# A change to a kernel

A Trainium2 kernel in raw Bass. Each change is traced through the code before it is run; then its result is given, and at the end why.

## The inputs

From the reference program:

~~~python
kernel_name = 'mk_seq_postln_d2_jaxref_r8_2346e7'
~~~

The reference program's inputs, by name, type and shape:

~~~text
L0_attn_x: float32 [4, 512, 128]
L0_attn_A_log: float32 [1, 1, 64]
L0_attn_Dmat: float32 [64, 128]
L0_attn_W_in: float32 [256, 128]
L0_attn_b_in: float32 [256]
L0_attn_W_xp: float32 [64, 128]
L0_attn_b_xp: float32 [64]
L0_attn_W_out: float32 [128, 128]
L0_attn_b_out: float32 [128]
L0_attn_gamma: float32 [128]
L0_attn_beta: float32 [128]
L0_ffn_gate_w: float32 [64, 128]
L0_ffn_gate_bias: float32 [64]
L0_ffn_Wg: float32 [64, 88, 128]
L0_ffn_Wu: float32 [64, 88, 128]
L0_ffn_Wd: float32 [64, 128, 88]
L0_ffn_Sg: float32 [176, 128]
L0_ffn_Su: float32 [176, 128]
L0_ffn_Sd: float32 [128, 176]
L1_attn_Wq: float32 [128, 128]
L1_attn_bq: float32 [128]
L1_attn_Wk: float32 [128, 128]
L1_attn_bk: float32 [128]
L1_attn_Wv: float32 [128, 128]
L1_attn_bv: float32 [128]
L1_attn_Wo: float32 [128, 128]
L1_attn_bo: float32 [128]
L1_ffn_k0: bool [256, 512]
L1_ffn_k1: bool [512, 512]
L1_ffn_k2: bool [512, 128]
L1_ffn_s0: float32 []
L1_ffn_s1: float32 []
L1_ffn_s2: float32 []
~~~

## The kernel

This version passes the check below. Parts that the changes do not touch are left out, as marked.

~~~python
from contextlib import ExitStack
import concourse.bass as bass
from concourse import mybir
P = 128
ALU = mybir.AluOpType
ACT = mybir.ActivationFunctionType
F32 = mybir.dt.float32
BF16 = mybir.dt.bfloat16
U8 = mybir.dt.uint8
U32 = mybir.dt.uint32
I32 = mybir.dt.int32
AX_X = mybir.AxisListType.X
EPS = 1e-5
ROUTED_SCALE = 2.5
HEADS = 16
GROUPS = 8
GROUPS_KEPT = 4
TOP_K = 8
def build(nc, x, a_log, dmat, w_in, b_in, w_xp, b_xp, w_out, b_out, gamma, beta,
          gate_w, gate_bias, w_gu, w_d, w_sh, w_shd, w_qkv, b_qk, b_v, w_o, b_o, k0, k1, k2, s012, ident, out):
    B, L, M = x.shape
    T = B * L
    NT = T // P
    TB = L // P
# ... lines 25 to 28 left out
    I = I2 // 2
    KI = 96
    TILES = (NT * 3 // 8, NT - NT * 3 // 8)
    FIRST = (0, TILES[0])
    BODY = 16
    BLOCKS = [-(-(n * P * TOP_K + E * (P - 1)) // (P * BODY)) * BODY for n in TILES]
# ... lines 35 to 37 left out
    COLS = [-(-n // P) for n in BLOCKS]
    HT = NT // 2
    AHEAD = 8
    HD = M // HEADS
    HG = 4
# ... lines 43 to 54 stand in the diff
        def sb(name, shape, dt=F32):
            return ctx.enter_context(nc.sbuf_tensor(name, shape, dt))
        def sem(name):
            return ctx.enter_context(nc.semaphore(name))
        xt = sb("xt", [P, NT, M])
        xT = sb("xT", [P, T])
        tmp = sb("tmp", [P, NT, M])
        xb = sb("xb", [P, NT, M])
        big = sb("big", [P, 4, T])
        zT, xpT = big[:, 0].rearrange("p (b l) -> p b l", b=B), big[:, 1].rearrange("p (b l) -> p b l", b=B)
        uT = big[:, 2, 0:T // 2].rearrange("p (b l) -> p b l", b=B // 2)
        hT = big[:, 2, T // 2:T].rearrange("p (b l) -> p b l", b=B // 2)
        ysT = big[:, 3].rearrange("p (l b) -> p l b", b=B)
# ... lines 68 to 93 left out
        before = sb("before", [P, GROUPS, GROUPS])
        keep = sb("keep", [P, NT, E])
        places = sb("places", [P, 3, E * NT], BF16)
        selb, incb, exb = ([places[:, i, E * FIRST[f]:E * (FIRST[f] + TILES[f])].rearrange("p (e t) -> p e t", t=TILES[f])
                            for f in range(2)] for i in range(3))
        keep2 = [sb(f"keep2{f}", [P, E, TILES[f]], BF16) for f in range(2)]
        tri, onesb = sb("tri", [P, P], BF16), sb("onesb", [P, P], BF16)
        ones_e = sb("ones_e", [P, E])
        nblk, endb, baserow = sb("nblk", [P, E]), sb("endb", [P, E]), sb("baserow", [P, E])
        thr = sb("thr", [P, TILES[1]])
# ... lines 104 to 107 left out
        dst = sb("dst", [P, NT, TOP_K])
        idx = sb("idx", [P, NT, TOP_K], U32)
        wk = sb("wk", [P, NT, TOP_K])
        wsum = sb("wsum", [P, TOP_K])
# ... lines 112 to 127 left out
        SH = 2 * HEADS
        half = SH * L // 2
        qst = arena[:, 0:half].bitcast(BF16).rearrange("p (h n) -> p h n", h=SH)
        kst = arena[:, half:2 * half].bitcast(BF16).rearrange("p (h n) -> p h n", h=SH)
        assert 2 * half + 3 * TOP_K * M <= E * (I2 + M)
        xin = big[:, 0].rearrange("p (q j m) -> p q j m", q=4, m=M)
# ... lines 134 to 139 stand in the diff
        ering = big[:, 2:4].rearrange("p a (s n) -> p (a s) n", n=L)
        kf = arena[:, 2 * half:2 * half + 3 * TOP_K * M].bitcast(BF16)
        w0 = kf[:, 0:F]
        w1 = kf[:, F:F + FC * F].rearrange("p (c n) -> p c n", c=FC)
        w2 = kf[:, F + FC * F:F + FC * F + FC * M].rearrange("p (c n) -> p c n", c=FC)
        mlp = arena[:, 0:2 * half].bitcast(BF16)
        assert 3 * NP * T <= 2 * half * 2 and FC * L == T
        xp = mlp[:, 0:NP * T].rearrange("p (c n) -> p c n", c=NP)
        h1, h2 = (mlp[:, NP * T * a:NP * T * (a + 1)].rearrange("p (c k n) -> p c k n", c=NP, k=FC) for a in (1, 2))
        hid, rest = (big[:, a].rearrange("p (c n) -> p c n", c=FC) for a in (0, 2))
        qf, qr, oT = (t[:].rearrange("p t e -> p (t e)").rearrange("p (o n) -> p o n", o=2) for t in (sc, ra, ch))
        parts = places[:].rearrange("p a n -> p (a n)").rearrange("p (o c n) -> p o c n", o=2, c=NP)
        vs = keep[:].rearrange("p t e -> p (t e)").rearrange("p (k m h c) -> p k m h c", k=2, m=TB, h=HG)
        mx = sb("mx", [P, 2, HG * TB])
        mr = sb("mr", [P, 2, HG * TB])
        mp = sb("mp", [P, 2, P // (HG * TB), HG * TB], BF16)
        zeros = sb("zeros", [P, 4 * M])
        mT = sb("mT", [NP * HG * TB, 2, P], BF16)
        rc = sb("rc", [P, TB, HG])
        def banks_of(f):
            banks = -(-E * TILES[f] // 512)
# ... lines 161 to 172 stand in the diff
        s_idb, s_const, s_decay = sem("s_idb"), sem("s_const"), sem("s_decay")
        s_st, s_rstd, s_v, s_p, s_xn = sem("s_st"), sem("s_rstd"), sem("s_v"), sem("s_p"), sem("s_xn")
        s_tr, s_trs = sem("s_tr"), sem("s_trs")
        s_xz, s_xzs, s_u, s_h = sem("s_xz"), sem("s_xzs"), sem("s_u"), sem("s_h")
        s_y, s_ys, s_yo, s_xb = sem("s_y"), sem("s_ys"), sem("s_yo"), sem("s_xb")
        s_lg, s_lgs = sem("s_lg"), sem("s_lgs")
# ... lines 179 to 193 stand in the diff
        s2_ready, exp_ready, pv_done = sem("s2_ready"), sem("exp_ready"), sem("pv_done")
        vs_ready, o_evac, o_turn, o_norm = sem("vs_ready"), sem("o_evac"), sem("o_turn"), sem("o_norm")
        rc_done, s_vs = sem("rc_done"), sem("s_vs")
        s_pr, s_kf, s_f, s_fs, s_out, s_r = sem("s_pr"), sem("s_kf"), sem("s_f"), sem("s_fs"), sem("s_out"), sem("s_r")
# ... lines 198 to 228 stand in the diff
            for q in range(B):
                sp.dma_start(xt[:, TB * q:TB * q + TB, :], x.rearrange(tiled, p=P)[:, TB * q:TB * q + TB, :]).then_inc(s_x[q], 16)
            for dst, src in ((w_in_s[:], w_in), (w_xp_s[:], w_xp), (dmat_s[0:S], dmat), (dmat_s[S:2 * S], dmat),
                             (w_out_s[:], w_out), (gamma_s[:], gamma), (beta_s[:], beta), (b_in_s[:], b_in),
                             (b_xp_s[0:S], b_xp), (b_xp_s[S:2 * S], b_xp), (decay[0:S], a_log), (decay[S:2 * S], a_log),
                             (gate_s[:], gate_w), (bias_row[:], gate_bias.broadcast_to([P, E])),
                             (rows[:, 0], b_out.broadcast_to([P, M]))):
                sp.dma_start(dst, src).then_inc(s_w, 16)
            def clear_rows(f):
                sp.dma_start(xd[f].rearrange("(p b c) m -> p b (c m)", p=P, c=4),
                             zeros[:].unsqueeze(1).broadcast_to([P, BLOCKS[f] // 4, 4 * M])).then_inc(s_zero[f], 16)
# ... lines 240 to 245 left out
            sp.dma_start(wshd_s[I:KI].rearrange("p a m -> p (a m)"), zeros[I:KI, 0:2 * M]).then_inc(s_we, 16)
            sp.dma_start(arena[I:KI, E * I2:E * (I2 + M)].rearrange("p (a n) -> p a n", n=4 * M),
                         zeros[I:KI].unsqueeze(1).broadcast_to([KI - I, E // 4, 4 * M])).then_inc(s_we, 16)
            clear_rows(1)
            for dst, src in ((rows[:, 1], b_v.broadcast_to([P, M])), (rows[:, 2], b_o.broadcast_to([P, M])),
                             (w_qkv_s[:], w_qkv), (w_o_s[:], w_o), (b_qk_s[:], b_qk), (s_row[:], s012.broadcast_to([P, 3])),
# ... lines 252 to 257 stand in the diff
                    at, n = AHEAD + f * BLOCKS[0] + P * c, min(P, BLOCKS[f] - P * c)
                    sp.dma_start(tab[0:1, at:at + n], eid[0:n, f * COLS[0] + c:f * COLS[0] + c + 1]).then_inc(s_tab, 16)
            sp.wait_ge(s_sc[0], 16 * TILES[0] * TOP_K)
            xq, oq = ([a.rearrange("(q j p) m -> p q j m", j=4, p=P) for a in d] for d in (xd, od))
            QUADS = [n // 4 for n in BLOCKS]
            def quads(q, done, src, dst, store):
                for r in range(4):
                    if src is not None:
                        sp.wait_ge(xt_ready, done * 2 + (2 * r + 2))
                        sp.dma_start(xin[:, r], src[:, bass.ds(q + r, 1)].rearrange("p a j m -> p (a j) m")).then_inc(ld[r], 16)
# ... lines 268 to 273 left out
                quads(q + 4, q, xq[0], oq[0], q)
            sp.wait_ge(s_sc[1], 16 * TILES[1] * TOP_K)
            quads(0, QUADS[0] - 4, xq[1], oq[0], QUADS[0] - 4)
            with sp.Fori(0, BODIES[1] - 1) as j:
                q = sp.snap(j * 4)
# ... lines 279 to 313 stand in the diff
            sp.wait_ge(s_out, 16 * B)
            sp.wait_ge(s_we, 16 * 6)
            sp.wait_ge(s_wa, 16 * 9)
        @block.gpsimd
        def _(pool):
# ... lines 319 to 323 left out
            def rstd_of(k):
                pool.wait_ge(s_st, k + 1)
                q = k % B
                r = rstd[:, TB * q:TB * q + TB]
                own(pool.tensor_scalar(r, mv[:, TB * q:TB * q + TB, 1], EPS, None, ALU.add))
                pool.tensor_tensor(r, r, minus_half[:], ALU.pow).then_inc(s_rstd, 1)
            own(pool.memset(minus_half[:], -0.5))
            own(pool.memset(zeros[:], 0.0))
# ... lines 332 to 334 left out
            for q in range(B):
                rstd_of(q)
            own(pool.tensor_tensor(xb[:], xt[:], xt[:], ALU.add))
            pool.wait_ge(s_w, 16 * 15)
            pool.tensor_tensor(xb[:], xb[:], rows[:, 0:1].broadcast_to([P, NT, M]), ALU.add).then_inc(s_xb, 1)
# ... lines 340 to 348 left out
            own(pool.memset(onesb[:], 1.0))
            own(pool.memset(ones_e[:], 1.0))
            own(pool.memset(tab[:], 0))
            own(pool.iota(thr[:], [[P, TILES[1]]], base=0, channel_multiplier=0, allow_small_or_imprecise_dtypes=True))
# ... lines 353 to 356 left out
            pool.sem_inc(s_const, 1)
            for q in range(B, 2 * B):
                rstd_of(q)
            for f in range(2):
# ... lines 361 to 363 left out
                for t in range(FIRST[f], FIRST[f] + TILES[f]):
                    for k in range(TOP_K):
                        pool.indirect_dma_start(out=xd[f], out_offset=bass.IndirectOffsetOnAxis(ap=idx[:, t, k:k + 1], axis=0),
                                                in_=xt[:, t], in_offset=None).then_inc(s_sc[f], 16)
            own(pool.memset(vs, 0.0))
            own(pool.memset(vs[:, :, :, :, HD:HD + 1], 1.0))
            pool.sem_inc(s_vs, 1)
            def bring(f, t, slot, landed):
                for k in range(TOP_K):
# ... lines 373 to 376 left out
            for t in range(TILES[0]):
                if t >= 4:
                    pool.wait_ge(comb, TOP_K * (t - 3))
                bring(0, t, gb[:, t % 4], g_in[t % 4])
                pool.wait_ge(g_in[t % 4], 16 * TOP_K * (t // 4 + 1))
                pool.sem_inc(rows_back, 1)
            rstd_of(2 * B)
            for r in range(4):
# ... lines 385 to 407 stand in the diff
            lower = xbT[:].rearrange("p u a m -> p (u a m)")
            upper = hmT[:].rearrange("p u a m -> p (u a m)")
            own(pool.tensor_scalar(upper, kb[:, 0], 2.0, None, ALU.mult))
            own(pool.tensor_scalar(lower, kb[:, 1], 2.0, None, ALU.mult))
# ... lines 412 to 415 left out
            qk_parts(3)
            pool.wait_ge(s_xn, 3 * B)
            pool.tensor_tensor(xb[:], xt[:], rows[:, 2:3].broadcast_to([P, NT, M]), ALU.add).then_inc(s_xb, 1)
            for q in range(3 * B, 5 * B):
                rstd_of(q)
        @block.scalar
        def _(act):
# ... lines 423 to 431 left out
            for b in range(B):
                turned(b, xT[:, L * b:L * b + L], scale=gamma_s[:], bias=beta_s[:])
            for o, (dst, f) in enumerate(((xpT, ACT.Silu), (zT, ACT.Sigmoid))):
# ... lines 435 to 437 left out
            for a in range(2):
                for b in range(2 * a, 2 * a + 2):
                    turned(B + b, xT[:, L * b:L * b + L])
# ... lines 441 to 450 left out
            def act_pair(s, u, earlier=0):
                static = isinstance(s, int)
# ... lines 453 to 475 left out
            def turn_in(b, bank):
                act.wait_ge(s_tr, 2 * B + b + 1)
                act.activation(xT[:, L * b:L * b + L], ps[:, bank, :], ACT.Identity).then_inc(s_trs, 1)
            def qk_in(b, o, bank):
# ... lines 480 to 486 stand in the diff
            for b in range(2):
                turn_in(b, 4 * b)
                for o in range(2):
                    qk_in(b, o, 4 + o)
            def stage_values(i, k):
                act.activation(vs[:, k, :, :, 0:HD], vt[:, bass.ds(i, 1)].rearrange("p a m (h d) -> p (a m) h d", h=HG),
                               ACT.Copy).then_inc(vs_ready, 1)
            def exps(i, mt):
                for h in range(HG):
                    act.wait_ge(s2_ready, HG * TB * i + (HG * mt + h + 1))
                    if h == 0:
                        act.wait_ge(pv_done, TB * i + (mt + 1))
                    act.activation(ering[:, HG * (mt % 2) + h], ps[:, 4 + h % 2, :], ACT.Exp, scale=SCALE).then_inc(exp_ready, 1)
            def act_group(i, k):
                for mt in range(1, TB):
                    exps(i, mt)
                    if mt == 1 and (not isinstance(i, int) or i + 1 < NGR):
                        stage_values(i + 1, 1 - k)
                    if isinstance(i, int) and mt == 2 and i in TURN_IN:
                        turn_in(TURN_IN[i], 7)
                    if isinstance(i, int) and mt >= 2 and i in QK_IN:
                        qk_in(QK_IN[i], mt - 2, 7)
                if not isinstance(i, int) or i + 1 < NGR:
                    exps(i + 1, 0)
                act.wait_ge(pv_done, TB * i + (TB + 2))
                if not isinstance(i, int) or i >= 2:
                    act.wait_ge(o_turn, i - 1)
                act.activation(oT[:, k], ps[:, 6, :], ACT.Copy).then_inc(o_evac, 1)
# ... lines 515 to 523 stand in the diff
            with act.Fori(HEAD_GROUPS // 2, NGR // 2 - 1) as j:
                i = act.snap(j * 2)
                act_group(i, 0)
                act_group(i + 1, 1)
            act_group(NGR - 2, 0)
            act_group(NGR - 1, 1)
            for b in range(B):
                turned(3 * B + b, xT[:, L * b:L * b + L])
            def mlp_input(b):
                act.wait_ge(s_tr, 4 * B + b + 1)
                act.activation(xp[:, 0, L * b:L * b + L], ps[:, 4 + b, :], ACT.Copy)
                act.activation(xT[:, L * b:L * b + L], ps[:, 4 + b, :], ACT.Copy).then_inc(s_trs, 1)
# ... lines 536 to 562 left out
        def _(v):
# ... lines 564 to 568 left out
            def stats(src, q):
                for t in range(TB * q, TB * q + TB):
                    ins = v.bn_stats(st[:, t], src[:, t])
                own(ins)
                for t in range(TB * q, TB * q + TB):
                    ins = v.bn_aggr(mv[:, t], st[:, t])
                ins.then_inc(s_st, 1)
            def normalise(dst, src, k):
                q = k % B
                v.wait_ge(s_rstd, k + 1)
                v.wait_ge(s_st, k + 1)
                for t in range(TB * q, TB * q + TB):
                    ins = v.tensor_scalar(dst[:, t], src[:, t], mv[:, t, 0:1], rstd[:, t:t + 1], ALU.subtract, ALU.mult)
                ins.then_inc(s_xn, 1)
# ... lines 583 to 587 left out
            for q in range(B):
                v.wait_ge(s_x[q], 16)
                stats(xt, q)
            for q in range(B):
                normalise(tmp, xt, q)
            v.wait_ge(s_w, 16 * 15)
            v.wait_ge(s_decay, 2)
            for j in range(B // 2):
                v.wait_ge(s_u, 2 * j + 2)
                own(v.tensor_scalar(uT[:, j], ps[:, j, :], b_xp_s[:], None, ALU.add))
                v.tensor_tensor_scan(hT[:, j], decay[:].broadcast_to([P, L]), uT[:, j], 0.0, ALU.mult, ALU.add).then_inc(s_h, 1)
# ... lines 599 to 603 left out
            def add_mixer(q):
                v.wait_ge(s_yo, q + 1)
                own(v.tensor_tensor(tmp[:, TB * q:TB * q + TB], ps[:, q].rearrange("p (t m) -> p t m", m=M),
                                    xb[:, TB * q:TB * q + TB], ALU.add))
                stats(tmp, q)
            add_mixer(0)
            add_mixer(1)
            normalise(xt, tmp, B)
            normalise(xt, tmp, B + 1)
            add_mixer(2)
            add_mixer(3)
            v.wait_ge(s_const, 1)
            def shared(t):
# ... lines 617 to 620 left out
                if t >= 2:
                    v.wait_ge(d_ready, t - 1)
                    v.tensor_tensor(xb[:, t - 2], ps[:, 6 + t % 2, 0:M], xt[:, t - 2], ALU.add).then_inc(s_sh, 1)
            def route(f):
# ... lines 625 to 628 left out
                n = TILES[f]
                ts = slice(FIRST[f], FIRST[f] + n)
                fsc, fch, fra, frb, fkeep, fgs, fcnt = sc[:, ts], ch[:, ts], ra[:, ts], rb[:, ts], keep[:, ts], gs[:, ts], cnt[:, ts]
                v.wait_ge(s_lgs, f + 1)
                own(v.tensor_tensor(fch, fsc, bias_row[:].unsqueeze(1).broadcast_to([P, n, E]), ALU.add))
                c4 = fch.rearrange("p t (g a) -> p t g a", a=EG)
                m1, m2, m3, m4 = g1[:, ts], g2[:, ts], g3[:, ts], g4[:, ts]
# ... lines 636 to 644 left out
                first, second, third = fra[:, :, 32:40], fra[:, :, 40:48], fra[:, :, 48:56]
                v.tensor_tensor(first, m3[:, :, :, 0], m3[:, :, :, 1], ALU.max)
# ... lines 647 to 650 left out
                own(v.tensor_tensor(fgs, first, second, ALU.add))
                a4 = fra.rearrange("p t (g j) -> p t g j", j=GROUPS)
                b4 = frb.rearrange("p t (g j) -> p t g j", j=GROUPS)
                other = fgs.unsqueeze(2).broadcast_to([P, n, GROUPS, GROUPS])
                mine = fgs.unsqueeze(3).broadcast_to([P, n, GROUPS, GROUPS])
# ... lines 656 to 659 left out
                own(v.tensor_tensor(b4, b4, before[:].unsqueeze(1).broadcast_to([P, n, GROUPS, GROUPS]), ALU.mult))
# ... lines 661 to 715 left out
                v.tensor_scalar(idx[:, ts], dst[:, ts], -1.0, None, ALU.add).then_inc(s_idx, 1)
                if f == 0:
                    normalise(xt, tmp, B + 3)
                for c in range(COLS[f]):
                    col = slice(f * COLS[0] + c, f * COLS[0] + c + 1)
# ... lines 721 to 731 left out
            own(v.tensor_tensor(rb[:], ra[:], cnt[:].unsqueeze(2).broadcast_to([P, NT, E]), ALU.mult))
            def weights_of(t, step):
                ts = bass.ds(t, 1)
                if step == 0:
                    v.tensor_tensor(picked, ch[:, ts].broadcast_to([P, TOP_K, E]),
                                    dst[:, ts].rearrange("p t k -> p (t k)").unsqueeze(2).broadcast_to([P, TOP_K, E]), ALU.is_equal).then_inc(s_wk, 1)
                    return
                v.wait_ge(s_wk, t * 4 + step)
                if step == 1:
                    v.tensor_tensor(picked, picked, rb[:, ts].broadcast_to([P, TOP_K, E]), ALU.mult).then_inc(s_wk, 1)
                elif step == 2:
                    v.tensor_reduce(wsum[:], picked, AX_X, ALU.add).then_inc(s_wk, 1)
                else:
                    v.tensor_copy(wk[:, ts].rearrange("p t k -> p (t k)"), wsum[:]).then_inc(s_wk, 1)
            def dve_pair(s, u):
                static = isinstance(s, int)
# ... lines 748 to 761 left out
            def add_row(t, k):
                if k >= 1:
                    v.wait_ge(comb, t * TOP_K + k)
                ts = bass.ds(t, 1)
                v.scalar_tensor_tensor(out=tmp[:, ts], in0=gb[:, bass.ds(t % 4, 1), k], scalar=wk[:, ts, k], in1=(tmp if k else xb)[:, ts],
                                       op0=ALU.mult, op1=ALU.add).then_inc(comb, 1)
# ... lines 768 to 772 left out
            with v.Fori(0, TILES[0]) as t:
# ... lines 774 to 776 left out
            for t in range(BODIES[0] + 2 + TILES[0], NT):
                dve_body(t, 8 * t)
            stats(tmp, 0)
            dve_pair(NPAIR, 0)
            normalise(xt, tmp, 2 * B)
            def combine(tiles, k):
                for n, t in enumerate(tiles):
                    slot, landed, count = back_slot(t)
                    if k == 0:
                        v.wait_ge(landed, count)
                    else:
                        v.wait_ge(comb, TOP_K * tiles[0] + len(tiles) * (k - 1) + n + 1)
                    v.scalar_tensor_tensor(out=tmp[:, t], in0=slot[:, k], scalar=wk[:, t, k:k + 1],
                                           in1=(tmp if k else xb)[:, t], op0=ALU.mult, op1=ALU.add).then_inc(comb, 1)
                if k == TOP_K - 1:
                    v.wait_ge(comb, TOP_K * (tiles[-1] + 1))
            def qk_parts(b, o):
                v.wait_ge(s_qks, 2 * b + o + 1)
                own(v.tensor_tensor(qr[:, o], qf[:, o], parts[:, o, 0], ALU.subtract))
                own(v.tensor_copy(parts[:, o, 1], qr[:, o]))
                v.tensor_tensor(parts[:, o, 2], qr[:, o], parts[:, o, 1], ALU.subtract).then_inc(s_part, 1)
            def v_in(b, bank):
                v.wait_ge(s_vv, b + 1)
                v.tensor_tensor(vt[:, GB * b:GB * b + GB].rearrange("p g m c -> p m g c"),
                                ps[:, bank].rearrange("p (m g c) -> p m g c", m=TB, g=GB),
                                rows[:, 1:2].rearrange("p a (g c) -> p a g c", g=GB).broadcast_to([P, TB, GB, HG * HD]),
                                ALU.add).then_inc(s_vvs, 1)
            v.wait_ge(s_wa, 16 * 9)
            for o in range(2):
                qk_parts(0, o)
# ... lines 807 to 809 left out
            def row_max(i, k, h, a):
                v.wait_ge(s1_ready, 2 * HG * i + (2 * h + a + 1))
                v.tensor_reduce(mx[:, k, TB * h + 2 * a:TB * h + 2 * a + 2], ps[:, 2 * a:2 * a + 2, :], AX_X,
                                ALU.max).then_inc(s1_free, 1)
            def copy_max(i, k):
                v.wait_ge(mT_ready, i + 1)
                if not (isinstance(i, int) and i < 2):
                    v.wait_ge(max_in, 16 * i - 16)
                v.tensor_copy(mT[:, k], ps[0:NP * HG * TB, 7, 0:P // 2].bitcast(BF16)).then_inc(mT_copied, 1)
            def norm_out(i, k, step):
                turnedv = ps[:, 7].rearrange("p (m h c) -> p m h c", m=TB, h=HG)
                if step == 0:
                    v.wait_ge(o_turn, i + 1)
                    v.reciprocal(rc[:], turnedv[:, :, :, HD]).then_inc(rc_done, 1)
                    return
                v.wait_ge(rc_done, i + 1)
                dst = otg[:, bass.ds(i // GB, 1), :, bass.ds(i % GB, 1), :].rearrange("p b m g (h c) -> p (b m) (g h) c", h=HG)
                v.tensor_tensor(dst, turnedv[:, :, :, 0:HD], rc[:].unsqueeze(3).broadcast_to([P, TB, HG, HD]),
                                ALU.mult).then_inc(o_norm, 1)
            def split_max(i, k, step):
                nm, r = mx[:, k], mr[:, k]
                if step == 0:
                    v.wait_ge(s1_free, 2 * HG * i + (2 * HG + 2))
                    if not (isinstance(i, int) and i < 2):
                        v.wait_ge(mT_ready, i - 1)
                    v.scalar_tensor_tensor(out=mp[:, k, 0], in0=nm, scalar=-1.0, in1=zeros[:, 0:HG * TB], op0=ALU.mult, op1=ALU.add).then_inc(s_r, 1)
                elif step == 1:
                    v.wait_ge(s_r, 3 * i + 1)
                    v.scalar_tensor_tensor(out=r, in0=nm, scalar=-1.0, in1=mp[:, k, 0], op0=ALU.mult, op1=ALU.subtract).then_inc(s_r, 1)
                elif step == 2:
# ... lines 840 to 844 left out
            def dve_group(i, k):
                ahead = not isinstance(i, int) or i + 2 < NGR
                after = not isinstance(i, int) or i + 1 < NGR
                for h in range(HG):
                    for a in range(2):
                        if ahead:
                            row_max(i + 2, k, h, a)
                        if after and h == 0 and a == 1:
                            copy_max(i + 1, 1 - k)
                        if isinstance(i, int) and i in COMBINED:
# ... lines 855 to 860 stand in the diff
                        split_max(i + 2, k, step)
                    if out and step < 2:
                        norm_out(i - 1, 1 - k, step)
            for h in range(HG):
# ... lines 865 to 868 left out
            v.wait_ge(s_wk, 4 * NT)
            for k in range(TOP_K):
                combine(COMBINED[-2], k)
            stats(tmp, 1)
# ... lines 873 to 881 stand in the diff
                    normalise(xt, tmp, 2 * B + 1)
            for o in range(2):
                qk_parts(1, o)
            v_in(1, 6)
            for step in range(4):
# ... lines 887 to 900 stand in the diff
                dve_group(i + 1, 1)
            dve_group(NGR - 2, 0)
            dve_group(NGR - 1, 1)
            for step in range(2):
                norm_out(NGR - 1, 1, step)
            v.wait_ge(s_xb, 2)
            def add_x(q):
                v.wait_ge(s_pr, q + 1)
                own(v.tensor_tensor(tmp[:, TB * q:TB * q + TB], ps[:, 4 + q].rearrange("p (t m) -> p t m", m=M),
                                    xb[:, TB * q:TB * q + TB], ALU.add))
                stats(tmp, q)
            def mlp_input(q):
                v.wait_ge(s_trs, 4 * B + q + 1)
                cols = slice(L * q, L * q + L)
# ... lines 915 to 929 left out
            def add_mlp(q):
                v.wait_ge(s_fo, q + 1)
                made = ps[:, 4:4 + TB, 0:M] if q == B - 1 else ps[:, 4 + q].rearrange("p (t m) -> p t m", m=M)
                own(v.scalar_tensor_tensor(out=tmp[:, TB * q:TB * q + TB], in0=made,
                                           scalar=s_row[:, 2:3], in1=xt[:, TB * q:TB * q + TB], op0=ALU.mult, op1=ALU.add))
                stats(tmp, q)
            add_x(0)
            add_x(1)
            normalise(xt, tmp, 3 * B)
            add_x(2)
            normalise(xt, tmp, 3 * B + 1)
            mlp_input(0)
            add_x(3)
            normalise(xt, tmp, 3 * B + 2)
            mlp_input(1)
            hidden(0, 0)
            normalise(xt, tmp, 3 * B + 3)
            mlp_input(2)
            for b in range(B):
# ... lines 949 to 951 left out
                else:
                    normalise(xt, tmp, 4 * B + b - 1)
# ... lines 954 to 956 left out
            normalise(xt, tmp, 5 * B - 1)
        @block.tensor
        def _(pe):
            pe.wait_ge(s_idf, 16)
            def turn(k, src):
                if k >= B:
                    pe.wait_ge(s_trs, k - B + 1)
                for t in range(TB):
                    ins = pe.transpose(ps[:, k % B, P * t:P * t + P], src(TB * (k % B) + t), idf[:])
                ins.then_inc(s_tr, 1)
            for b in range(B):
                pe.wait_ge(s_xn, b + 1)
                turn(b, lambda t: tmp[:, t])
            pe.wait_ge(s_w, 16 * 15)
            def to_xz(b, o):
                pe.matmul(ps[:, 4 + b, :], w_in_s[:, M * o:M * o + M], xT[:, L * b:L * b + L], start=True, stop=True).then_inc(s_xz, 1)
# ... lines 973 to 1012 left out
            for f in range(2):
                for b in range(2 * f, 2 * f + 2):
                    pe.wait_ge(s_xn, B + b + 1)
                    turn(B + b, lambda t: xt[:, t])
# ... lines 1017 to 1024 left out
                pe.wait_ge(s_const, 1)
                pe.wait_ge(s_cum, f + 1)
                for c, es in enumerate(banks_of(f)):
                    cols = slice(es.start * TILES[f], es.stop * TILES[f])
                    bank = ps[:, 4 + f + c, 0:cols.stop - cols.start]
                    pe.matmul(bank, tri[:], selb[f].rearrange("p e t -> p (e t)")[:, cols], start=True, stop=False)
                    pe.matmul(bank, onesb[:], exb[f].rearrange("p e t -> p (e t)")[:, cols], start=False, stop=True)
                pe.matmul(ps[:, 6 + f, 0:E], onesb[:], incb[f][:, :, TILES[f] - 1], start=True, stop=True).then_inc(s_pos, 1)
            def pe_pair(s, u, expert):
                static = isinstance(s, int)
# ... lines 1035 to 1059 left out
            def experts_of(first, blocks):
                _, got = nc.values_load_multi_w_load_instructions(
                    tab[0:1, bass.ds(first + (AHEAD + blocks[0]), len(blocks))], engines=[mybir.EngineType.PE],
# ... lines 1063 to 1079 left out
            def turn_in(b, bank):
                pe.wait_ge(s_xn, 2 * B + b + 1)
                for t in range(TB):
                    ins = pe.transpose(ps[:, bank, P * t:P * t + P], xt[:, TB * b + t], idf[:])
                ins.then_inc(s_tr, 1)
            def q_or_k(b, o, bank):
# ... lines 1086 to 1088 left out
                pe.matmul(ps[:, bank, :], w_qkv_s[:, M * o:M * o + M], xT[:, L * b:L * b + L], start=True, stop=True).then_inc(s_qk, 1)
            def v_in(b, bank):
                if b >= 1:
                    pe.wait_ge(s_vvs, b)
                for t in range(TB):
                    ins = pe.matmul(ps[:, bank, P * t:P * t + P], xT[:, L * b + P * t:L * b + P * t + P], w_qkv_s[:, 2 * M:3 * M],
                                    start=True, stop=True)
                ins.then_inc(s_vv, 1)
# ... lines 1097 to 1102 left out
            def head(i, h):
                if isinstance(i, int):
                    return slice(HG * (i % (2 * GB)) + h, HG * (i % (2 * GB)) + h + 1)
                return bass.ds(i % (2 * GB) * HG + h, 1)
            def flat(ap):
                return ap.rearrange("p a n -> p (a n)")
            def max_scores(i, h, c):
                if c % 2 == 0:
                    pe.wait_ge(s1_free, 2 * HG * i + (2 * h + c // 2 + 1))
                ins = pe.matmul(ps[:, c, :], flat(kst[0:KD, head(i, h), P * c:P * c + P]), flat(qst[0:KD, head(i, h), :]),
# ... lines 1113 to 1115 left out
            def scores(i, mt, h):
                if mt == 0 and h == 0:
                    pe.wait_ge(max_in, 16 * i + 16)
                pe.wait_ge(exp_ready, HG * TB * i + (HG * mt + h + 1))
                pe.matmul(ps[:, 4 + h % 2, :], flat(qst[0:KS, head(i, h), P * mt:P * mt + P]), flat(kst[0:KS, head(i, h), :]),
                          start=True, stop=True).then_inc(s2_ready, 1)
            def values(i, k, mt):
                if mt == 0:
                    pe.wait_ge(vs_ready, i + 1)
                    if not isinstance(i, int) or i >= 1:
                        pe.wait_ge(o_evac, i)
                pe.wait_ge(exp_ready, HG * TB * i + (HG * (mt + 1) + 2))
                for h in range(HG):
                    ins = pe.matmul(ps[32 * h:32 * h + 32, 6, :], vs[:, k, mt, h], ering[:, HG * (mt % 2) + h],
                                    start=(mt == 0), stop=(mt == TB - 1))
                ins.then_inc(pv_done, 1)
            def turn_max(i, k):
                pe.wait_ge(split_done, i + 1)
                if not isinstance(i, int) or i >= 3:
                    pe.wait_ge(o_norm, i - 2)
                pe.transpose(ps[:, 7, 0:P // 2].bitcast(BF16), mp[:, k].rearrange("p c n -> p (c n)"), idb[:]).then_inc(mT_ready, 1)
            def turn_out(i, k):
                pe.wait_ge(o_evac, i + 1)
                if isinstance(i, int):
                    bank_back(i + 1)
                if not isinstance(i, int) or i + 2 < NGR:
                    pe.wait_ge(mT_copied, i + 3)
                else:
                    pe.wait_ge(o_norm, i)
                for c in range(TB):
                    ins = pe.transpose(ps[:, 7, P * c:P * c + P], oT[:, k, P * c:P * c + P], idf[:])
                ins.then_inc(o_turn, 1)
            def pe_group(i, k):
# ... lines 1149 to 1155 stand in the diff
                            if ahead:
                                max_scores(i + 2, mt, h)
                            continue
                        if mt == 0 and h == 3 and after:
                            turn_max(i + 1, 1 - k)
                        if mt == 1 and h == 3 and static and i < HEAD_GROUPS:
                            later_sequence(i, 0)
                        if mt == 2 and h == 2 and static and i < HEAD_GROUPS:
# ... lines 1164 to 1168 left out
                        elif after:
                            scores(i + 1, 0, h)
                    values(i, k, mt)
            def later_sequence(i, step):
                if step == 0 and (i in TURN_IN or i in QK_IN or i in V_IN):
                    pe.wait_ge(mT_copied, i + 2)
                if step == 0 and i in TURN_IN:
                    turn_in(TURN_IN[i], 7)
                if i in QK_IN:
                    q_or_k(QK_IN[i], step, 7)
                if step == 0 and i in V_IN:
                    v_in(V_IN[i], 7)
            def bank_back(i):
                if i in TURN_IN:
                    pe.wait_ge(s_trs, 2 * B + TURN_IN[i] + 1)
                if i in QK_IN:
                    pe.wait_ge(s_qks, 2 * QK_IN[i] + 2)
                if i in V_IN:
                    pe.wait_ge(s_vvs, V_IN[i] + 1)
            pe.wait_ge(stack_ready, 1)
            for h in range(HG):
# ... lines 1190 to 1192 left out
            pe.wait_ge(stack_ready, 2)
            for h in range(HG):
# ... lines 1195 to 1202 left out
            pe.wait_ge(s_vvs, 2)
            for h in range(HG):
                scores(0, 0, h)
            for i in range(HEAD_GROUPS):
                pe_group(i, i % 2)
            with pe.Fori(HEAD_GROUPS // 2, NGR // 2 - 1) as j:
# ... lines 1209 to 1211 left out
            pe_group(NGR - 2, 0)
            pe_group(NGR - 1, 1)
            turn_out(NGR - 2, 0)
            turn_out(NGR - 1, 1)
            def out_in(b):
                pe.wait_ge(o_norm, GB * (b + 1))
                turn(3 * B + b, lambda t: ot[:, t])
            def project(b):
                pe.wait_ge(s_trs, 3 * B + b + 1)
                for t in range(TB):
                    ins = pe.matmul(ps[:, 4 + b, P * t:P * t + P], xT[:, L * b + P * t:L * b + P * t + P], w_o_s[:], start=True, stop=True)
# ... lines 1223 to 1229 left out
            def mlp_input(b):
                pe.wait_ge(s_xn, 3 * B + b + 1)
                for t in range(TB):
                    ins = pe.transpose(ps[:, 4 + b, P * t:P * t + P], xt[:, TB * b + t], idf[:])
                ins.then_inc(s_tr, 1)
            def hidden(b, layer):
                for c in range(FC):
# ... lines 1237 to 1241 left out
                    for kk in range(FC if layer else 1):
# ... lines 1243 to 1245 left out
                        for part in range(NP):
                            ins = pe.matmul(ps[:, c, :], w, h1[:, part, kk] if layer else xp[:, part, L * b:L * b + L],
                                            start=(kk == 0 and part == 0), stop=(part == NP - 1 and (not layer or kk == FC - 1)))
                    ins.then_inc(s_f, 1)
            def mlp_output(b):
                if b == B - 1:
                    pe.wait_ge(s_st, 4 * B + b)
                    for kk in range(FC):
                        pe.wait_ge(s_fs, (2 * b + 1) * FC + kk + 1)
                        for t in range(TB):
                            for part in range(NP):
                                ins = pe.matmul(ps[:, 4 + t, 0:P], h2[:, part, kk, P * t:P * t + P], w2[:, kk],
                                                start=(kk == 0 and part == 0), stop=(kk == FC - 1 and part == NP - 1))
# ... lines 1259 to 1262 left out
                for t in range(TB):
                    for kk in range(FC):
                        for part in range(NP):
                            ins = pe.matmul(ps[:, 4 + b, P * t:P * t + P], h2[:, part, kk, P * t:P * t + P], w2[:, kk],
                                            start=(kk == 0 and part == 0), stop=(kk == FC - 1 and part == NP - 1))
# ... lines 1268 to 1280 left out
def kernel(**inputs):
# ... lines 1282 to 1288 left out
    arrays = {
        "x": a["L0_attn_x"], "a_log": a["L0_attn_A_log"].reshape(-1, 1), "dmat": a["L0_attn_Dmat"],
        "w_in": a["L0_attn_W_in"].T, "b_in": a["L0_attn_b_in"].reshape(2, P).T, "w_xp": a["L0_attn_W_xp"].T,
# ... lines 1292 to 1310 left out
~~~

## The check

Each version is built for the chip and then run in the instruction-level simulator with its race detector on. The run must end, and the outputs must be finite and agree with the reference within bounds. A version can fail by a data race, a semaphore race, a deadlock, NaN or inf, wrong values, a read of memory that it has not written, or a refusal by the build. The simulator fills memory that was never written with NaN and refuses most reads of bytes that still belong to an earlier tile.

## Change 1, to the kernel above

~~~diff
--- before.py
+++ after.py
@@ -43,12 +43,15 @@
     GB = HEADS // HG
     NGR = B * GB
     SCALE = float(M) ** -0.5
-    TURN_IN, QK_IN, V_IN = {2: 2, 5: 3}, {3: 2, 6: 3}, {4: 2, 7: 3}
-    HEAD_GROUPS = 8
-    COMBINED = {-2: (6, 7), -1: (8, 9), 0: (10, 11), 1: (12,), 2: (13,), 3: (14, 15)}
+    TURN_IN, QK_IN, V_IN = {3: 2, 6: 3}, {4: 2, 7: 3}, {5: 2, 8: 3}
+    HEAD_GROUPS = 10
+    STACKS_AT = (0, 0, 6, 9)
+    COMBINED = {-2: (6, 7), 0: (8, 9), 1: (10,), 2: (11,), 3: (12,), 4: (13,), 5: (14, 15)}
     NP = 3
-    KD = 96
+    ND = NP * HD
+    KD = NP * ND
     KS = KD + NP
+    PARTS = (NP, 2 * NP - 1)
     F = k1.shape[0]
     FC = F // P
     with ExitStack() as ctx:
@@ -134,6 +137,7 @@
         ob = big[:, 1].rearrange("p (q j m) -> p q j m", q=4, m=M)
         gb = big[:, 2:4].rearrange("p a (s k m) -> p (a s) k m", k=TOP_K, m=M)
         gb2 = arena[:, 2 * half:2 * half + 3 * TOP_K * M].rearrange("p (s k m) -> p s k m", k=TOP_K, m=M)
+        late_slot = big[:, 1, T - TOP_K * M:T].rearrange("p (k m) -> p k m", m=M)
         vt = big[:, 0].rearrange("p (i m c) -> p i m c", i=NGR, m=TB)
         ot = big[:, 1].rearrange("p (t m) -> p t m", t=NT)
         otg = big[:, 1].rearrange("p (b m g c) -> p b m g c", b=B, m=TB, g=GB)
@@ -161,12 +165,11 @@
             return [slice(E // banks * c, E // banks * (c + 1)) for c in range(banks)]
         def back_slot(t):
             n = t - FIRST[1]
-            if n < 4:
-                return gb[:, n], g_in[n], 16 * TOP_K * (len(range(n, TILES[0], 4)) + 1)
-            return gb2[:, (n - 4) % 3], g2_in[(n - 4) % 3], 16 * TOP_K * ((n - 4) // 3 + 1)
+            return (late_slot if n % 4 == 3 else gb2[:, n % 4]), g2_in[n % 4], 16 * TOP_K * (n // 4 + 1)
         ps = ctx.enter_context(nc.psum_tensor("ps", [P, 8, 512], F32))
         xd, od = ([nc.dram_tensor(f"{n}{f}", (BLOCKS[f] * P, M), F32, kind="Internal").ap() for f in range(2)] for n in ("xd", "od"))
-        scr = nc.dram_tensor("scr", (2, B, NP, HD, HEADS, L), BF16, kind="Internal").ap()
+        scr = [nc.dram_tensor(f"scr{o}", (B, PARTS[o], HD, HEADS, L), BF16, kind="Internal").ap() for o in range(2)]
+        one_rows = nc.dram_tensor("one_rows", (NP, HEADS * L), BF16, kind="Internal").ap()
         s_idf = sem("s_idf")
         s_x = [sem(f"s_x{q}") for q in range(B)]
         s_w, s_we, s_wa = sem("s_w"), sem("s_we"), sem("s_wa")
@@ -179,15 +182,15 @@
         s_zero = [sem(f"s_zero{f}") for f in range(2)]
         s_zeros, s_cum, s_pos, s_idx, s_eid, s_tab = (sem(n) for n in ("s_zeros", "s_cum", "s_pos", "s_idx", "s_eid", "s_tab"))
         ld, stq, g_in = ([sem(f"{n}{r}") for r in range(4)] for n in ("ld", "stq", "g_in"))
-        s_sc, g2_in = ([sem(f"{n}{r}") for r in range(k)] for n, k in (("s_sc", 2), ("g2_in", 3)))
+        s_sc, g2_in = ([sem(f"{n}{r}") for r in range(k)] for n, k in (("s_sc", 2), ("g2_in", 4)))
         rows_back, comb, s_wk = sem("rows_back"), sem("comb"), sem("s_wk")
         xt_ready, x_copied, s_sh = sem("xt_ready"), sem("x_copied"), sem("s_sh")
         gu_ready, sg_ready, hm_ready = sem("gu_ready"), sem("sg_ready"), sem("hm_ready")
         th_ready, th_copied, d_ready, acc_done = sem("th_ready"), sem("th_copied"), sem("d_ready"), sem("acc_done")
         s_qk, s_qks, s_part = sem("s_qk"), sem("s_qks"), sem("s_part")
         s_pw = [sem(f"s_pw{o}") for o in range(2)]
-        s_stk = [sem(f"s_stk{b}") for b in range(B)]
-        s_pad, s_vv, s_vvs = sem("s_pad"), sem("s_vv"), sem("s_vvs")
+        s_stk = [sem(f"s_stk{r}") for r in range(2 * GB)]
+        s_ones, s_one_rows, s_vv, s_vvs = sem("s_ones"), sem("s_one_rows"), sem("s_vv"), sem("s_vvs")
         stack_ready = sem("stack_ready")
         s1_ready, s1_free, split_done = sem("s1_ready"), sem("s1_free"), sem("split_done")
         mT_ready, mT_copied, max_in = sem("mT_ready"), sem("mT_copied"), sem("max_in")
@@ -198,31 +201,23 @@
         s_fo, s_hid, s_rest, s_mid, s_xp = sem("s_fo"), sem("s_hid"), sem("s_rest"), sem("s_mid"), sem("s_xp")
         block = ctx.enter_context(nc.Block())
         tiled = "b (t p) m -> p (b t) m"
-        STK = 1 + NP
         def write_parts(sp, b):
             for o in range(2):
                 sp.wait_ge(s_part, 2 * b + o + 1)
-                for c in range(NP):
-                    sp.dma_start(scr[o, b, c].rearrange("d h n -> h d n"), parts[:, o, c]).then_inc(s_pw[o], 16)
-        def load_stack(sp, b, first=0, heads=HEADS):
-            h0 = HEADS * (b % 2) + first
-            hs, src = slice(h0, h0 + heads), slice(first, first + heads)
-            sp.wait_ge(s_pw[0], 16 * NP * (b + 1))
-            sp.dma_start(qst[0:NP * NP * HD, hs, :].rearrange("p h n -> p (h n)"),
-                         scr[0, b, :, :, src].rearrange("c d h n -> (c d) (h n)").unsqueeze(0).broadcast_to([NP, NP * HD, heads * L])).then_inc(s_stk[b], 16)
-            sp.wait_ge(s_pw[1], 16 * NP * (b + 1))
-            for c in range(NP):
-                sp.dma_start(kst[NP * HD * c:NP * HD * (c + 1), hs, :].rearrange("p h n -> p (h n)"),
-                             scr[1, b, c, :, src].rearrange("d h n -> d (h n)").unsqueeze(0).broadcast_to([NP, HD, heads * L])).then_inc(s_stk[b], 16)
-        def stacked(sp, b, loads=1):
-            sp.wait_ge(s_stk[b], 16 * STK * loads)
+                for c in range(PARTS[o]):
+                    sp.dma_start(scr[o][b, c].rearrange("d h n -> h d n"), parts[:, o, c % NP]).then_inc(s_pw[o], 16)
+        def load_stack(sp, i):
+            b, g = i // GB, i % GB
+            hd = HG * (i % (2 * GB))
+            for o, stack in enumerate((qst, kst)):
+                sp.wait_ge(s_pw[o], 16 * PARTS[o] * (b + 1))
+                for a in range(NP):
+                    c = o * a
+                    sp.dma_start(stack[ND * a:ND * a + ND, hd:hd + HG, :].rearrange("p h n -> p (h n)"),
+                                 scr[o][b, c:c + NP, :, HG * g:HG * g + HG].rearrange("c d h n -> (c d) (h n)")).then_inc(s_stk[i % (2 * GB)], 16)
+        def stacked(sp, i):
+            sp.wait_ge(s_stk[i % (2 * GB)], 16 * 2 * NP * (i // (2 * GB) + 1))
             sp.sem_inc(stack_ready, 1)
-        def pad_stack(sp, h0, heads):
-            for stack in (qst, kst):
-                sp.dma_start(stack[NP * NP * HD:KD, h0:h0 + heads].rearrange("p (a h) n -> p a (h n)", h=2),
-                             zeros[NP * NP * HD:KD].bitcast(BF16).unsqueeze(1).broadcast_to([KD - NP * NP * HD, heads // 2, 2 * L])).then_inc(s_pad, 16)
-            sp.dma_start(qst[KD:KS, h0:h0 + heads].rearrange("p h (a n) -> p (h a) n", n=P),
-                         onesb[KD:KS].unsqueeze(1).broadcast_to([NP, heads * L // P, P])).then_inc(s_pad, 16)
         @block.sync
         def _(sp):
             sp.dma_start(idf[:], ident).then_inc(s_idf, 16)
@@ -252,6 +247,9 @@
                              (kb[:], k0.rearrange("(a p) n -> p a n", p=P)), (kb1[:], k1.rearrange("(c p) n -> p c n", p=P)),
                              (kb2[:], k2.rearrange("(c p) n -> p c n", p=P))):
                 sp.dma_start(dst, src).then_inc(s_wa, 16)
+            sp.wait_ge(s_const, 1)
+            sp.dma_start(one_rows.rearrange("c (p n) -> c p n", n=P // 2).rearrange("c p n -> (c p) n").rearrange("(p a) n -> p a n", p=P),
+                         onesb[:, 0:P // 2].unsqueeze(1).broadcast_to([P, NP * HEADS * L // (P * (P // 2)), P // 2])).then_inc(s_one_rows, 16)
             for f in range(2):
                 sp.wait_ge(s_eid, f + 1)
                 for c in range(COLS[f]):
@@ -279,35 +277,31 @@
                 quads(q + 4, q + QUADS[0], xq[1], oq[1], q)
             quads(0, QUADS[0] + QUADS[1] - 4, None, oq[1], QUADS[1] - 4)
             sp.wait_ge(d_ready, NT + NPAIR)
-            pad_stack(sp, 0, HG)
+            sp.wait_ge(s_one_rows, 16)
+            for b in range(2):
+                sp.dma_start(qst[KD:KS, HEADS * b:HEADS * b + HEADS].rearrange("p h n -> p (h n)"), one_rows).then_inc(s_ones, 16)
             write_parts(sp, 0)
-            load_stack(sp, 0, 0, HG)
-            sp.wait_ge(s_pad, 48)
+            for i in range(GB):
+                load_stack(sp, i)
+            sp.wait_ge(s_ones, 32)
             stacked(sp, 0)
-            load_stack(sp, 0, HG, HEADS - HG)
-            pad_stack(sp, HG, HEADS - HG)
-            sp.wait_ge(s_pad, 96)
-            stacked(sp, 0, loads=2)
+            stacked(sp, 1)
             for i in range(NGR):
                 sp.wait_ge(mT_copied, i + 1)
                 hd = HG * (i % (2 * GB))
                 sp.dma_start(kst[KD:KS, hd:hd + HG, :].rearrange("p h n -> p (h n)"), mT[:, i % 2, :]).then_inc(max_in, 16)
                 sp.wait_ge(max_in, 16 * (i + 1))
-                if i == 0:
-                    write_parts(sp, 1)
-                    load_stack(sp, 1)
-                    pad_stack(sp, HEADS, HEADS)
-                if i == 1:
-                    sp.wait_ge(s_pad, 144)
-                    stacked(sp, 1)
-                for b in range(2, B):
-                    if QK_IN.get(i - 1) == b:
+                if i + 2 < NGR and i + 2 != 2 * GB:
+                    stacked(sp, i + 2)
+                for b in range(1, B):
+                    if i == STACKS_AT[b]:
                         write_parts(sp, b)
-                    if i == GB * (b - 1):
-                        sp.wait_ge(s2_ready, HG * TB * i)
-                        load_stack(sp, b)
-                    if i == GB * (b - 1) + 1:
-                        stacked(sp, b)
+                        for n in range(GB * b, GB * b + GB):
+                            if n >= 2 * GB:
+                                sp.wait_ge(s2_ready, HG * TB * (n - 2 * GB + 1))
+                            load_stack(sp, n)
+                            if n == 2 * GB:
+                                stacked(sp, n)
             for q in range(B):
                 sp.wait_ge(s_xn, 4 * B + q + 1)
                 sp.dma_start(out.rearrange(tiled, p=P)[:, TB * q:TB * q + TB, :], xt[:, TB * q:TB * q + TB, :]).then_inc(s_out, 16)
@@ -385,23 +379,20 @@
                 pool.wait_ge(stq[r], 16 * sum(BODIES))
             for t in range(FIRST[1], NT):
                 n = t - FIRST[1]
-                if n < 4:
-                    pool.wait_ge(comb, TOP_K * (max(range(n, TILES[0], 4)) + 1))
-                if n >= 7:
-                    last = [max(ts) for ts in COMBINED.values() if t - 3 in ts][0]
+                if n == 3:
+                    rstd_of(2 * B + 1)
+                if n == 7:
+                    rstd_of(2 * B + 2)
+                if n >= 4:
+                    last = [max(ts) for ts in COMBINED.values() if t - 4 in ts][0]
                     pool.wait_ge(comb, TOP_K * (last + 1))
                 bring(1, t, *back_slot(t)[:2])
-                if n == 3:
-                    rstd_of(2 * B + 1)
-                if n == 6:
-                    rstd_of(2 * B + 2)
             def qk_parts(b):
                 for o in range(2):
                     pool.wait_ge(s_qks, 2 * b + o + 1)
                     own(pool.tensor_tensor(qr[:, o], qf[:, o], parts[:, o, 0], ALU.subtract))
                     own(pool.tensor_copy(parts[:, o, 1], qr[:, o]))
                     pool.tensor_tensor(parts[:, o, 2], qr[:, o], parts[:, o, 1], ALU.subtract).then_inc(s_part, 1)
-            qk_parts(2)
             rstd_of(2 * B + 3)
             pool.wait_ge(s_wa, 16 * 9)
             pool.wait_ge(comb, TOP_K * NT)
@@ -480,7 +471,7 @@
                 act.wait_ge(s_qk, 2 * b + o + 1)
                 if b >= 1:
                     act.wait_ge(s_part, 2 * (b - 1) + o + 1)
-                    act.wait_ge(s_pw[o], 16 * NP * b)
+                    act.wait_ge(s_pw[o], 16 * PARTS[o] * b)
                 act.activation(parts[:, o, 0], ps[:, bank, :], ACT.Identity, bias=b_qk_s[:, o:o + 1])
                 act.activation(qf[:, o], ps[:, bank, :], ACT.Identity, bias=b_qk_s[:, o:o + 1]).then_inc(s_qks, 1)
             act.wait_ge(s_wa, 16 * 9)
@@ -515,9 +506,7 @@
             act.wait_ge(s_vs, 1)
             act.wait_ge(s_vvs, 2)
             stage_values(0, 0)
-            act.wait_ge(comb, TOP_K * (FIRST[1] + 2))
             exps(0, 0)
-            act.wait_ge(comb, TOP_K * (FIRST[1] + 4))
             for i in range(HEAD_GROUPS):
                 act_group(i, i % 2)
             act.wait_ge(s_vvs, B)
@@ -855,6 +844,10 @@
                             combine(COMBINED[i], 2 * h + a)
                         if isinstance(i, int) and i in V_IN and h == 2 and a == 0:
                             v_in(V_IN[i], 7)
+                        if isinstance(i, int) and i in TURN_IN and h == 1 and a == 0:
+                            normalise(xt, tmp, 2 * B + TURN_IN[i])
+                        if isinstance(i, int) and QK_IN.get(i - 1) == 2 and h == 1:
+                            qk_parts(2, a)
                 out = not isinstance(i, int) or i >= 1
                 for step in range(4):
                     if ahead:
@@ -873,9 +866,6 @@
             for h in range(HG):
                 for a in range(2):
                     row_max(1, 1, h, a)
-                    if h >= 2:
-                        combine(COMBINED[-1], 4 * h + 2 * a - 8)
-                        combine(COMBINED[-1], 4 * h + 2 * a - 7)
                 if h == 0:
                     copy_max(0, 0)
                 if h == 1:
@@ -887,14 +877,8 @@
                 split_max(1, 1, step)
             for i in range(HEAD_GROUPS):
                 dve_group(i, i % 2)
-                if i == 0:
-                    stats(tmp, 2)
-                elif i == 1:
-                    normalise(xt, tmp, 2 * B + 2)
-                elif i == 3:
-                    stats(tmp, 3)
-                elif i == 4:
-                    normalise(xt, tmp, 2 * B + 3)
+                if i + 1 in TURN_IN:
+                    stats(tmp, TURN_IN[i + 1])
             with v.Fori(HEAD_GROUPS // 2, NGR // 2 - 1) as j:
                 i = v.snap(j * 2)
                 dve_group(i, 0)
@@ -1149,7 +1133,7 @@
                 static = isinstance(i, int)
                 ahead, after = not static or i + 2 < NGR, not static or i + 1 < NGR
                 if ahead:
-                    pe.wait_ge(stack_ready, (i + 2) // GB + 2)
+                    pe.wait_ge(stack_ready, i + 3)
                 for mt in range(TB):
                     for what, h in (("s", 0), ("s", 1), ("m", 0), ("m", 1), ("m", 2), ("s", 2), ("m", 3), ("s", 3)):
                         if what == "m":
~~~

### Trace

1. The hunks in order.
 - Constants: `TURN_IN/QK_IN/V_IN` move one group later, `HEAD_GROUPS` 8→10, `STACKS_AT` is new, `COMBINED` is spread out, ND=24, KD 96→72, KS 99→75, PARTS=(3,5).
 - `late_slot` is `big[:, 1, 1024:2048]`. `back_slot` uses `gb2` slots 0–2 plus `late_slot`, with four `g2_in`.
 - `scr` is split in two DRAM tensors; `one_rows` is new.
 - Semaphores: `s_stk` has eight, `s_ones` and `s_one_rows` replace `s_pad`.
 - SP: new `write_parts`, `load_stack`, `stacked`, the `one_rows` fill, and the main loop.
 - Pool: bring order, `rstd_of` places, `qk_parts(2)` removed.
 - ACT: `s_pw` count, two `comb` waits removed.
 - DVE: normalise, `qk_parts(2)`, `stats` moved; `COMBINED[-1]` removed.
 - PE: waits `stack_ready, i + 3`.

2. Shapes and values of the stack. M=128, B=4, L=512, HD=8, GB=4, NGR=16. For o=1 five DMAs store `parts[:, o, c % NP]`: parts 0,1,2,0,1. `load_stack` gives qst rows 24a..24a+23 parts 0,1,2 and kst block a parts a, a+1, a+2 modulo 3. The row products are q_j·k_(a+j): over a=0..2 all nine pairs occur once, as before. Both sides are [24, 2048]. Rows 72:75 are ones in qst and the maxima in kst. `max_scores` reads 0:72, so no row lacks a writer once the pad is gone.

3. Is `one_rows` well formed and ordered? (3, 8192) becomes 384 rows of 64, then [128, 3, 64]; the source is `onesb[:, 0:64]` broadcast by 3·16·512/8192 = 3. SP waits `s_const` 1, which Pool raises after `own(pool.memset(onesb...))`. The next thing SP waited for, `s_eid`, already follows DVE's `v.wait_ge(s_const, 1)`, so the new wait adds no cycle. SP waits `s_one_rows` 16 before reading it, and `s_ones` 32 before `stacked(0)`. Closed.

4. Counts on `s_stk`. Each group adds 6·16=96 to `s_stk[i % 8]`; `stacked` waits 96·(i//8+1). Could group 8's load add to slot 0 before the wait for group 0? SP runs stacked 0 and 1, then 2..7 at i=0..5, and only at i=6 loads 8. Group 12 is loaded at i=9, long after stacked(4). Increments of `stack_ready`: 2, six, one at i=6, then 9..15 at i=7..13: 16 in all. The PE maximum is group 13 with 16. No ambiguous wait.

5. Overwriting stack slots. Loading n≥8 waits `s2_ready` 16·(n−7): n=8 needs 16, n=11 64, n=15 128, which cover the final score matmul of group n−8. The Trainium skill's TensorE page says matmuls complete in program order, so the earlier `max_scores` reads are finished too. The later mT write to rows 72:75 of that slot is on SP after the same wait.

6. Deadlock over the stacks. pe_group(6) needs 9, so stacked(8) at SP i=6. That needs mT_copied 7, from `copy_max(6)` in dve_group(5), and s_part 6. The latter comes from DVE `qk_parts(2, a)` at group 5, h=1, which waits s_qks 6 from act_group(4). PE group 5 suffices for all. At i=9 SP needs s_part 8: Pool `qk_parts(3)` after act_group(7). n=15 needs scores through group 7, while mT_copied 10 already places PE in group 8. pe_group(10) needs stacked(12) at i=10, after `copy_max(10)` in dve_group(9). At the start, pe_group(0) needs 3: stacked(2) at i=0, and `write_parts(1)` follows it with s_part 4 produced by DVE before its group loop. No cycle.

7. `s_part` now has DVE then Pool as producers. Could Pool's (3,0) stand in for DVE's (2,1)? PE q_or_k(3) is in group 7, after pe_group(6) waited stack_ready 9, which follows SP's wait on s_part 6. So DVE's increment is already there. The same chain orders reuse of `qr`; `s_pw` at 16·PARTS·b orders reuse of `parts`.

8. Return slots. For n≥4 Pool waits until tile t−4's combine set ends: n=4 and 5 comb 64, n=6 and 7 comb 80, n=8 88, n=9 96. Landed counts are 128·(n//4+1) on `g2_in[n % 4]`, and DVE waited the previous count before that comb. Does Pool stall DVE? At n=3 it waits stats(tmp,1), which needs tiles 6,7 (n=0,1) only. At n=7 it waits stats(tmp,2) after dve_group(2), which needs tiles up to 11 (n=5). Tile 12 (n=6) is brought before that wait, tile 13 after, for group 4. No cycle.

9. Does `late_slot` meet another owner of `big[:, 1]`? `ob` lies there; Pool first waits every `stq[r]` at 16·sum(BODIES), so all stores have read it. `otg` columns 1024 on are b≥2, first written by norm_out(8) in dve_group(9); tile 13's combine is on the same DVE in group 4. Closed. `gb2` is now filled from n=0, over expert weights: those same store waits follow all expert matmuls.

10. The removed ACT waits guarded `ering` over `gb`. Now `gb` serves only tiles 0–5. ACT still waits `s_vvs` 2, from DVE `v_in(1, 6)`, which comes after combine of tiles 6,7, whose wait reaches comb 64, so the add_row reads have ended. Closed.

11. Later sequences. In group 3 DVE does `normalise` at h=1, after row_max of head 1, whose scores PE issues before `later_sequence(3, 0)` at the last slot of mt=1. Rstd 11 comes from Pool at n=7, without PE. Group 6 likewise, with stats(tmp,3) after dve_group(5). V for b=2 lands in DVE group 5; PE's `bank_back` waits s_vvs 3 before going on, so stage_values(8) in act_group(7) follows it. Group 12 is staged after ACT's `s_vvs, B`. The call site of turn_out is left out; its printed waits agree with the shift.

12. The dynamic loops run j=5,6, groups 10–13, past every dictionary key (8 at most). Comb totals run 64, 80, 88, 96, 104, 112, 128. SBUF does not grow, and the semaphores grow by about six.

13. No fault was found. The riskiest new access is loading group 8 onward over stack slots still in use, closed by `sp.wait_ge(s2_ready, HG * TB * (n - 2 * GB + 1))`; next is `late_slot`, closed by the `stq` waits. The forecast is a pass, with the left-out lines as the remaining doubt.

Verdict before the run: it passes the check (chance of passing: 83 in 100).

### Result

The version passed the check. It also gave the right result on a Trainium2 chip.

## Why change 1 passed

A near version failed with a semaphore race:

~~~text
SemaphoreRace: SP (I-392) waits for semaphore $174 s_stk2 >= 96, which can be met by SP (I-326) (incremented it to 16), SP (I-327) (incremented it to 32), SP (I-328) (incremented it to 48), SP (I-330) (incremented it to 64), SP (I-331) (incremented it to 80), SP (I-332) (incremented it to 96) and also by SP (I-376) (incremented it to 112), SP (I-377) (incremented it to 128), SP (I-378) (incremented it to 144), SP (I-380) (incremented it to 160), SP (I-381) (incremented it to 176), SP (I-382) (incremented it to 192): on hardware the wait may pass after either.
~~~

From that version to this one:

~~~diff
--- before.py
+++ after.py
@@ -46,4 +46,5 @@
     TURN_IN, QK_IN, V_IN = {3: 2, 6: 3}, {4: 2, 7: 3}, {5: 2, 8: 3}
     HEAD_GROUPS = 10
+    STACKS_AT = (0, 0, 6, 9)
     COMBINED = {-2: (6, 7), 0: (8, 9), 1: (10,), 2: (11,), 3: (12,), 4: (13,), 5: (14, 15)}
     NP = 3
@@ -189,5 +190,5 @@
         s_qk, s_qks, s_part = sem("s_qk"), sem("s_qks"), sem("s_part")
         s_pw = [sem(f"s_pw{o}") for o in range(2)]
-        s_stk = [sem(f"s_stk{r}") for r in range(4)]
+        s_stk = [sem(f"s_stk{r}") for r in range(2 * GB)]
         s_ones, s_one_rows, s_vv, s_vvs = sem("s_ones"), sem("s_one_rows"), sem("s_vv"), sem("s_vvs")
         stack_ready = sem("stack_ready")
@@ -214,7 +215,7 @@
                     c = o * a
                     sp.dma_start(stack[ND * a:ND * a + ND, hd:hd + HG, :].rearrange("p h n -> p (h n)"),
-                                 scr[o][b, c:c + NP, :, HG * g:HG * g + HG].rearrange("c d h n -> (c d) (h n)")).then_inc(s_stk[i % 4], 16)
+                                 scr[o][b, c:c + NP, :, HG * g:HG * g + HG].rearrange("c d h n -> (c d) (h n)")).then_inc(s_stk[i % (2 * GB)], 16)
         def stacked(sp, i):
-            sp.wait_ge(s_stk[i % 4], 16 * 2 * NP * (i // 4 + 1))
+            sp.wait_ge(s_stk[i % (2 * GB)], 16 * 2 * NP * (i // (2 * GB) + 1))
             sp.sem_inc(stack_ready, 1)
         @block.sync
@@ -291,6 +292,8 @@
                 sp.dma_start(kst[KD:KS, hd:hd + HG, :].rearrange("p h n -> p (h n)"), mT[:, i % 2, :]).then_inc(max_in, 16)
                 sp.wait_ge(max_in, 16 * (i + 1))
+                if i + 2 < NGR and i + 2 != 2 * GB:
+                    stacked(sp, i + 2)
                 for b in range(1, B):
-                    if i == (0 if b == 1 else 6 if b == 2 else 9):
+                    if i == STACKS_AT[b]:
                         write_parts(sp, b)
                         for n in range(GB * b, GB * b + GB):
@@ -298,6 +301,6 @@
                                 sp.wait_ge(s2_ready, HG * TB * (n - 2 * GB + 1))
                             load_stack(sp, n)
-                if i + 2 < NGR:
-                    stacked(sp, i + 2)
+                            if n == 2 * GB:
+                                stacked(sp, n)
             for q in range(B):
                 sp.wait_ge(s_xn, 4 * B + q + 1)
~~~

The place most easily broken is the per-group stack semaphore. Each `load_stack` adds 6·16 = 96 to its `s_stk`, and groups n and n+8 share one under `s_stk[i % (2 * GB)]`. So group n+8's increments must be ordered after SP's wait for group n's 96, or after the increments which that wait counts. The first holds: stacked 0 and 1 run before the loop over `i`, and stacked 2 to 7 are done at i=0 to 5. Groups 8 to 11, which share with groups 0 to 3, are loaded only at i=6, and groups 12 to 15, which share with groups 4 to 7, at i=9. The exception `i + 2 != 2 * GB` moves stacked(8) behind group 8's own load.

The near version had four semaphores, `s_stk[i % 4]`, and called `stacked(sp, i + 2)` after the loading loop. At i=0 it had loaded group 2 and then, through `write_parts(sp, 1)` and its loop, group 6, before stacked(2). Both feed `s_stk2`: the message lists six increments to 96 and six more to 192, against a wait for 96. The rule comes from the message, and the Trainium skill's DMA page says the same: two DMAs in flight on one semaphore can fill each other's count. Eight semaphores remove it, since groups 2 and 6 then no longer share one. The earlier wait alone would not: with four, group 7 would still be loaded at i=0, before stacked(3) at i=1.

The trace in hindsight. The forecast was right. Step 4 decided it: it asked whether group 8's load could add to slot 0 before the wait for group 0, and answered from the order of `stacked`. Its counts hold: 96 per group, `stack_ready` 2+6+1+7 = 16. "Group 12 is loaded at i=9, long after stacked(4)" holds too, since stacked(4) is at i=2.

Step 11 rests partly on left-out lines (the `turn_out` call site), and step 13 keeps those lines as its doubt; the passing run and the chip run settle that. Step 13 names the overwrite of stack slots as riskiest; the near version shows the shared semaphore count was at least as fragile.

To carry over. When several DMA groups share a completion semaphore by a modulus, list in issue order each group's increments and its wait, and check that the earlier group's wait, or else the completion of all that group's increments, is ordered before the later group's first increment of that semaphore.
